# A change to a kernel

A Trainium2 kernel in raw Bass. Each change is traced through the code before it is run; then its result is given, and at the end why.

## The inputs

From the reference program:

~~~python
kernel_name = 'mk_gps_d2_gnn_r16_a26f34'
~~~

The reference program's inputs, by name, type and shape:

~~~text
x: float32 [3125, 256]
src: int32 [100000]
dst: int32 [100000]
edge_weight: float32 [100000]
L0_gnn_W_self: float32 [256, 256]
L0_gnn_W_neighbor: float32 [256, 256]
L0_gnn_bias: float32 [256]
L0_mix_W_qkv: float32 [256, 768]
L0_mix_b_qkv: float32 [768]
L0_mix_W_out: float32 [256, 256]
L0_mix_b_out: float32 [256]
L0_ffn_W1: float32 [256, 1024]
L0_ffn_b1: float32 [1024]
L0_ffn_Wg: float32 [1024, 8]
L0_ffn_bg: float32 [8]
L0_ffn_Wd: float32 [8, 1024, 256]
L0_ffn_bd: float32 [8, 256]
L1_gnn_weight: float32 [256, 256]
L1_gnn_bias: float32 [256]
L1_mix_Wq: float32 [256, 256]
L1_mix_bq: float32 [256]
L1_mix_Wk: float32 [256, 256]
L1_mix_bk: float32 [256]
L1_mix_Wv: float32 [256, 256]
L1_mix_bv: float32 [256]
L1_mix_Wo: float32 [256, 256]
L1_mix_bo: float32 [256]
L1_mix_W1: float32 [256, 1024]
L1_mix_b1: float32 [1024]
L1_mix_W2: float32 [1024, 256]
L1_mix_b2: float32 [256]
L1_mix_ln1_g: float32 [256]
L1_mix_ln1_b: float32 [256]
L1_mix_ln2_g: float32 [256]
L1_mix_ln2_b: float32 [256]
L1_ffn_Wg: float32 [256, 8]
L1_ffn_bg: float32 [8]
L1_ffn_W1: float32 [8, 256, 512]
L1_ffn_b1: float32 [8, 512]
L1_ffn_W2: float32 [8, 512, 256]
L1_ffn_b2: float32 [8, 256]
~~~

## The kernel

This version passes the check below. Parts that the changes do not touch are left out, as marked.

~~~python
import math
from contextlib import ExitStack
import concourse.bass as bass
from concourse import mybir
F32 = mybir.dt.float32
BF16 = mybir.dt.bfloat16
I32 = mybir.dt.int32
ALU = mybir.AluOpType
ACT = mybir.ActivationFunctionType
AX = mybir.AxisListType
N, E, D = 3125, 100000, 256
B = 125
NB = N // B
KC = D // 128
NT = E // B
TR, TC = 100, NT // 100
GS, GR = 8, 4
CH = GS * GR
NTP = NT + CH + 1
MAXT = NT - CH + 1
# ... lines 21 to 28 left out
NS = NB // G
HALVES = ((0, 3 * B), (3 * B, G * B))
PT = 2 * B
MAXP = -(-N // PT)
CAP = N + PT
# ... lines 34 to 41 stand in the diff
    eng.sem_clear(sem)
class Chain:
    def __init__(self, eng, sem):
        self.eng, self.sem, self.n = eng, sem, 0
# ... lines 46 to 49 left out
    def restart(self):
        if self.n:
            self.eng.sem_clear(self.sem)
        self.n = 0
def program(nc, a, out):
    ctx = ExitStack()
    with ctx:
        def sb(name, shape, dt=F32):
            return ctx.enter_context(nc.sbuf_tensor(name, shape, dt))
        def sem(name):
            return ctx.enter_context(nc.semaphore(name))
        def pair(name):
            return [sem(name + "0"), sem(name + "1")]
        banks = [ctx.enter_context(nc.psum_tensor(f"bank{i}", [128, 512], F32)) for i in range(8)]
        ps_agg, ps_kv = banks[0], banks[7]
# ... lines 65 to 70 left out
        agg_rows1 = nc.dram_tensor("agg_rows1", (N, D + 1), F32).ap()
# ... lines 72 to 80 left out
        base = sb("base", [B, NB])
        base_col = sb("base_col", [NB, 1])
        ones = sb("ones", [128, B])
# ... lines 84 to 90 left out
        dst_f = sb("dst_f", [B, NTP])
        w_f = sb("w_f", [B, NTP])
        src_i = sb("src_i", [B, NTP], I32)
        lo_tab = sb("lo_tab", [1, NB], I32)
        tail_n = sb("tail_n", [1, NB], I32)
        cum_tab = sb("cum_tab", [1, NB + 1], I32)
# ... lines 97 to 99 left out
        idx_tail = sb("idx_tail", [B, 1], I32)
        dst_cur = sb("dst_cur", [B, CH])
        w_cur = sb("w_cur", [B, CH])
        dst_tail = sb("dst_tail", [B, 1])
        w_tail = sb("w_tail", [B, 1])
        xg = sb("xg", [B, CH + 1, D + 1])
        oh = sb("oh", [B, CH + 1, B])
# ... lines 107 to 114 left out
        p_cur = sb("p_cur", [B, G])
# ... lines 116 to 148 left out
        def cut(at, n, parts=B):
# ... lines 150 to 166 left out
        y_big = xg[0:B, 0:NB, 0:D]
# ... lines 168 to 183 left out
        def scratch(rows, at, n):
            return xg[0:rows, at:at + n, :].rearrange("p a b -> p (a b)")
        e_i32 = [scratch(TR, 4 * i, 4)[:, 0:TC * B].bitcast(I32) for i in range(2)]
        e_f32 = [scratch(TR, 8 + 4 * i, 4)[:, 0:TC * B] for i in range(3)]
        dig_lo, dig_hi = (cut(2560 + i * (NT // 2), NT // 2).bitcast(BF16) for i in range(2))
        oh_lo = [cut(2560 + NT + i * (DT * B // 2), DT * B // 2).bitcast(BF16)
# ... lines 190 to 193 left out
        src_lo, src_hi = cut(2560 + NT, NT), cut(2560 + 2 * NT, NT)
        range_t = scratch(NB, 0, 16)
        t_min, t_max, t_msk, t_val, t_iot = (range_t[:, NT * i:NT * i + NT] for i in range(5))
# ... lines 197 to 209 left out
            sem(n) for n in ("gather_buffer_clear", "w_prep", "w_prep_ps", "w_prep2", "setup_done"))
        xg_full = [sem(f"rows_full{k}") for k in range(GR)]
        xg_free = [sem(f"rows_free{k}") for k in range(GR)]
# ... lines 213 to 220 stand in the diff
        h_act, h_dve, h_free = pair("hidden_ps_full"), pair("proj_ps_full"), pair("hidden_ps_free")
        y_dve, y_free = pair("y_ps_full"), pair("y_ps_free")
        ps_full = sem("ps_stage_full")
# ... lines 224 to 253 left out
        def rows(ap, s):
            return ap[ds(s * (G * B), G * B), :].rearrange("(i p) d -> p i d", p=B)
# ... lines 256 to 261 left out
        def pair_rows(ap, e, t):
            if isinstance(t, int):
                return ap[t * PT + e * CAP:t * PT + e * CAP + PT, :].rearrange("(i p) d -> p i d", p=B)
            return ap[ds(t * PT + e * CAP, PT), :].rearrange("(i p) d -> p i d", p=B)
        def loads(layer, e):
            return 16 * (2, 3)[layer] * (e // 2 + 1) + 16 * 2 * (E0 // 2) * layer
# ... lines 268 to 270 left out
        block = ctx.enter_context(nc.Block())
        @block.sync
        def _(sp):
# ... lines 274 to 276 left out
            def sorted_rows(layer):
                sp.wait_ge(routes_full, layer + 1)
# ... lines 279 to 282 left out
                sp.wait_ge(tails_stored, 16 * E0 * (layer + 1))
                sp.wait_ge((rowx_free, fout_free)[layer], 16)
                sp.wait_ge(scattered, 16 * (NB * (1, 3)[layer] + 1))
# ... lines 286 to 320 left out
            sp.dma_start(lo_tab[:, :], block_lo.rearrange("b o -> o b")).then_inc(blk_loaded, 16)
            sp.dma_start(tail_n[:, :], block_n.rearrange("b o -> o b")).then_inc(blk_loaded, 16)
# ... lines 323 to 331 left out
            with sp.Fori(0, NS) as s:
                take(sp, xa_used)
                sp.dma_start(x1, rows(a["x"], s)).then_inc(xa_in, 16)
                sp.dma_start(y, rows(feat0, s)).then_inc(xa_in, 16)
                take(sp, rowa_full)
                sp.dma_start(rows(rows_a, s), row_a).then_inc(rowa_free, 16)
# ... lines 338 to 343 left out
            with sp.Fori(0, NS) as s:
                take(sp, rowa_used)
                sp.dma_start(row_a, rows(rows_a, s)).then_inc(rowa_in, 16)
                take(sp, aggs_ready)
                sp.dma_start(agg_s[:, :, 0:D], rows(agg_rows0, s)).then_inc(rowa_in, 16)
                take(sp, rowx_full)
                sp.dma_start(rows(rows_x, s), x1).then_inc(rowx_free, 16)
            sorted_rows(0)
            for s in range(NS):
                sp.wait_ge(msg_full, s + 1)
                sp.dma_start(rows(feat1, s), msg[s % 2]).then_inc(msg_stored[s % 2], 16)
# ... lines 355 to 364 left out
            with sp.Fori(0, NS) as s:
                take(sp, q_full)
                sp.dma_start(rows(rows_b[:, 2 * D:3 * D], s), q1).then_inc(q_free, 16)
# ... lines 368 to 371 left out
            def nodes_in(s):
                take(sp, rowb_used)
                sp.dma_start(row_b, rows(rows_b, s)).then_inc(rowb_in, 16)
            def aggregates_in(s):
                take(sp, aggs_ready)
                take(sp, aggs_used)
                sp.dma_start(agg_s[:, :, :], rows(agg_rows1, s)).then_inc(aggs_in, 16)
            def result_out(s):
                take(sp, fout_full)
                sp.dma_start(rows(rows_x, s), f_out).then_inc(fout_free, 16)
# ... lines 382 to 389 left out
            def sum_step(s, j):
                if not (isinstance(s, int) and s < 2):
                    take(sp, sum_full[j])
                    sp.dma_start(rows(out, s - 2), sums[j][3]).then_inc(sum_free[j], 16)
                sp.dma_start(sums[j][0], rows(rows_x, s)).then_inc(sum_in[j], 16)
# ... lines 395 to 397 left out
            with sp.Fori(1, NS // 2) as p:
# ... lines 399 to 401 left out
            for j, s in ((1, NS - 2), (0, NS - 1)):
                take(sp, sum_full[j])
                sp.dma_start(rows(out, s), sums[j][3]).then_inc(sum_free[j], 16)
            for j in range(2):
                sp.wait_ge(sum_free[j], 16)
        @block.gpsimd
        def _(pool):
# ... lines 409 to 412 left out
            pool.memset(ones[:, :], 1.0)
            pool.memset(zeros[:, :], 0.0)
            pool.iota(next_col[:, :], [[1, 1]], base=1, channel_multiplier=1, allow_small_or_imprecise_dtypes=True)
            pool.iota(region[:, :], [[CAP, E0]], base=0, channel_multiplier=0, allow_small_or_imprecise_dtypes=True)
            pool.iota(pair_at[:, :], [[PT, MAXP]], base=0, channel_multiplier=0, allow_small_or_imprecise_dtypes=True)
            chain(pool.affine_select(out=ident[:, :], in_=ident[:, :], compare_op=ALU.not_equal, fill=1.0,
                                     base=0, pattern=[[-1, 128]], channel_multiplier=1))
            pool.iota(iota[:, :], [[1, B]], base=0, channel_multiplier=0, allow_small_or_imprecise_dtypes=True)
            pool.iota(base[:, :], [[B, NB]], base=0, channel_multiplier=0, allow_small_or_imprecise_dtypes=True)
            chain(pool.iota(base_col[:, :], [[1, 1]], base=0, channel_multiplier=B, allow_small_or_imprecise_dtypes=True))
            pool.memset(dst_f[:, NT:], -1.0)
            pool.memset(w_f[:, NT:], 0.0)
            chain(pool.memset(src_i[:, NT:], 0))
            chain.restart()
# ... lines 427 to 429 left out
            pool.iota(t_iot, [[1, NT]], base=0, channel_multiplier=0,
                      allow_small_or_imprecise_dtypes=True).then_inc(tile_iota, 1)
            take(pool, xg_clear)
            chain(pool.memset(xg[:, :, D:D + 1], 1.0))
            chain.restart()
            pool.wait_ge(feat0_stored, 80)
            pool.wait_ge(blk_loaded, 32)
            def indices(g):
                lo = pool.value_load(lo_tab[0:1, g % NB:g % NB + 1], min_val=0, max_val=NT - 1)
# ... lines 439 to 445 stand in the diff
                    take(pool, xg_free[k])
                    if k == GR - 1 and g + 1 < 2 * NB:
                        indices(g + 1)
                    for s in range(GS * k, GS * k + GS):
# ... lines 450 to 460 stand in the diff
                        bass.IndirectOffsetOnAxis(ap=idx_tail[:, 0:1], axis=0)).then_inc(tail_full, 16)
            def expert_w(layer, e):
                if layer or e >= 2:
                    take(pool, w_free[e % 2])
                full = w_full[e % 2]
                if layer == 0:
# ... lines 467 to 479 left out
            def collect(s, j, dsts):
                take(pool, got_used[j])
                n = len(dsts)
                chain(pool.tensor_copy(pos_get[j][:, 0:n, :], pos_tab[:, 0:n, ds(s * G, G)]))
                chain.restart()
# ... lines 485 to 510 left out
                pool.wait_ge(msg_stored[j], 16 * ((NS + 1 - j) // 2))
            for b in range(NB):
                gather(1, b, feat1)
# ... lines 514 to 520 stand in the diff
                expert_w(1, e)
            take(pool, sorted_done)
            with pool.Fori(0, NS // 2) as p:
# ... lines 524 to 526 left out
        @block.tensor
        def _(pe):
            def mm(o, w, r, first, last, check=True):
                return pe.matmul(o, w, r, start=first, stop=last, skip_group_check=not check)
            def zero(ps, cols, start, stop):
                return mm(ps[:, 0:cols], zero_w[:, :], zero_r[:, 0:cols], start, stop, False)
            def turn(ps, at, src, n=B):
                return pe.transpose(ps[:, at:at + n], src, ident[0:n, 0:n])
            def turn_rows(*srcs):
                for i in range(G):
                    take(pe, t_free[i % 2])
# ... lines 538 to 542 left out
                pe.wait_ge(t_full, i + 1)
                if i == G - 1:
                    pe.sem_clear(t_full)
# ... lines 546 to 552 stand in the diff
                if g >= 2:
                    pe.wait_ge(edge_ps_free, g - 1)
                ps = ps_h[g % 2]
# ... lines 556 to 567 left out
            for r in range(KC):
                for c in range(KC):
                    mm(ps_y[1][:, D * r:D * r + D], t4f[:, 128 * (KC * r + c):128 * (KC * r + c) + 128],
                       wo[:, c, :], c == 0, c == KC - 1)
            for c in range(KC):
# ... lines 573 to 599 stand in the diff
                    for t in range(DT):
                        last = mm(ps_kv[0:B, 0:NB], oh_lo[j][:, :, t], oh_hi[j][:, :, t], False, False, False)
                    last.then_inc(deg_free[j], 1)
            def hidden(w):
                for j in range(w.shape[2] // 128):
                    for half, (lo, hi) in enumerate(HALVES):
                        take(pe, h_free[half])
                        for c in range(KC):
                            last = mm(ps_h[half][:, 0:hi - lo], w[:, c, 128 * j:128 * j + 128], t4[:, c, lo:hi],
                                      c == 0, c == KC - 1)
                        last.then_inc(h_act[half], 1)
            def gates(lhs, n):
                take(pe, t_free[0])
                for i in range(G):
                    for j in range(n):
                        last = mm(ps_t[0][0:B, 8 * i:8 * i + 8], lhs(j, i), wg[:, j, :], j == 0, j == n - 1)
                last.then_inc(ps_full, 1)
            def ranks():
                take(pe, v_full)
                take(pe, t_free[0])
                for i in range(G):
                    o = ps_t[0][0:B, E0 * i:E0 * i + E0]
                    mm(o, upper[:, :], gate[:, i, :], True, i == 0)
                    for j in range(i):
                        mm(o, ones[0:B, :], gate[:, j, :], False, j == i - 1)
                for i in range(G):
                    last = mm(ps_t[0][0:B, E0 * G:E0 * G + E0], ones[0:B, :], gate[:, i, :], i == 0, i == G - 1)
                last.then_inc(ps_full, 1)
            def experts(layer, w1, w2, n):
                def turn_pair():
                    take(pe, xin_full, 16)
                    take(pe, t_free[0])
# ... lines 632 to 635 left out
                pe.wait_ge(routes_full, layer + 1)
                turn_pair()
                for e in range(E0):
                    trips = pe.value_load(pair_tab[0:1, e:e + 1], min_val=1, max_val=MAXP)
                    pe.wait_ge(w_full[e % 2], loads(layer, e))
                    with pe.Fori(0, trips):
                        take(pe, t_full)
                        for j in range(n):
                            take(pe, h_free[j % 2])
                            for c in range(KC):
                                last = mm(ps_h[j % 2][:, 0:PT], w1(e)[:, c, 128 * j:128 * j + 128], t4[:, c, 0:PT],
# ... lines 647 to 688 left out
            zero(ps_kv, 512, False, True).then_inc(sums_full, 1)
# ... lines 690 to 705 left out
            def layer0(s, more):
                def agg(i):
                    if i < more:
                        aggregate(s * AB + AA * NS + i, D, 0, 0)
                    if more:
                        degrees()
# ... lines 712 to 714 left out
                for i in range(G):
                    turned(i)
                    take(pe, y_free[i % 2])
                    for k, w in enumerate((wn, wn, kvo, kvo)):
                        last = mm(ps_y[i % 2][0:B, 0:D], at(k, i), w[:, k % 2, :], k == 0, k == 3)
                    last.then_inc(y_dve[i % 2], 1)
                agg(1)
# ... lines 722 to 725 left out
                hidden(w_h)
                agg(2)
                take(pe, ht_full[0])
                gates(lambda j, i: ht[:, j, B * i:B * i + B], J0)
                agg(3)
                ranks()
                if more:
                    degrees()
            def project1(s):
                pe.wait_ge(nodes_full, s + 1)
                turn_rows(n_big[:, G * s:G * s + G, :])
                for i in range(G):
                    turned(i)
                    take(pe, h_free[i % 2])
                    for c in range(KC):
                        last = mm(ps_h[i % 2][0:B, :], at(c, i), wqkv1[:, c, 0:512], c == 0, c == 1)
                    last.then_inc(h_dve[i % 2], 1)
                    take(pe, y_free[i % 2])
                    for c in range(KC):
                        last = mm(ps_y[i % 2][0:B, 0:D], at(c, i), wqkv1[:, c, 512:768], c == 0, c == 1)
                    last.then_inc(y_dve[i % 2], 1)
                aggregate(s, D + 1, 1, total)
                take(pe, phi_full)
                for i in range(G):
                    for c in range(KC):
                        last = mm(ps_kv[:, 129 * c:129 * c + 129], ek[:, i, D + 128 * c:D + 128 * c + 128], v1[:, i, c, :],
                                  False, False, False)
                last.then_inc(k4_used, 1)
            with pe.Fori(0, NS - 2) as s:
# ... lines 755 to 757 left out
            zero(ps_kv, NB, False, True).then_inc(deg_ps_full, 1)
            experts(0, lambda e: w_h, lambda e: wd_sb[e % 2], J0)
            zero(ps_kv, 258, True, False)
            total = pe.value_load(cum_tab[0:1, NB:NB + 1], min_val=NB, max_val=MAXT * NB)
# ... lines 762 to 773 stand in the diff
                    turned(i)
                    take(pe, h_free[i % 2])
# ... lines 776 to 782 stand in the diff
                    turned(i)
                    take(pe, y_free[i % 2])
# ... lines 785 to 807 stand in the diff
                    turned(i)
                    take(pe, y_free[i % 2])
# ... lines 810 to 826 stand in the diff
            chain = Chain(act, act_s)
            def copy_turned(n):
                for i in range(G):
# ... lines 830 to 832 left out
                    act.sem_inc(t_free[i % 2], 1)
                    act.sem_inc(t_full, 1)
                chain.restart()
# ... lines 836 to 841 left out
            def units(slot, n, b, func):
                for j in range(n):
                    for half, (lo, hi) in enumerate(HALVES):
                        take(act, h_act[half])
                        last = act.activation(ht[:, slot + j, lo:hi], ps_h[half][:, 0:hi - lo], func, bias=b(j))
                        if j < n - 1 or half == 0:
                            last.then_inc(h_free[half], 1)
                chain(last)
                act.sem_inc(h_free[1], 1)
                act.sem_inc(ht_full[slot // 4], 1)
                chain.restart()
            def keep_aggregate(b, ap):
                cols = ap.shape[1]
                take(act, agg_full)
                take(act, aggt_free, 16)
                chain(act.activation(agg_t[:, 0:cols], ps_agg[0:B, 0:cols], ACT.Copy))
                act.sem_inc(agg_free, 1)
                act.dma_start(ap[ds(b * B, B), :], agg_t[:, 0:cols]).then_inc(aggt_free, 16)
                chain.restart()
            def step_ready():
                take(act, aggt_free, 16)
                act.sem_inc(aggt_free, 16)
                act.sem_inc(aggs_ready, 1)
            def experts(layer, n, b):
                def copy_pair():
# ... lines 867 to 870 left out
                    act.sem_inc(t_free[0], 1)
                    act.sem_inc(t_full, 1)
                act.wait_ge(routes_full, layer + 1)
# ... lines 874 to 876 left out
                for e in range(E0):
                    trips = act.value_load(pair_tab[0:1, e:e + 1], min_val=1, max_val=MAXP)
                    first = act.value_load(before_tab[0:1, e:e + 1], min_val=e, max_val=ALLP - E0 + e)
                    with act.Fori(0, trips) as t:
                        for j in range(n):
                            take(act, h_act[j % 2])
                            last = act.activation(ht[:, j, 0:PT], ps_h[j % 2][:, 0:PT], ACT.Gelu, bias=b(e, j))
                            if j < n - 1:
                                last.then_inc(h_free[j % 2], 1)
                        chain(last)
                        act.sem_inc(ht_full[0], 1)
                        act.sem_inc(h_free[(n - 1) % 2], 1)
                        copy_pair()
                        take(act, yout_full)
                        pair = nc.s_assert_within(act.snap(first + t), 0, ALLP - 1,
                                                  skip_runtime_bounds_check_because="ALLP pairs hold all rows")
# ... lines 893 to 897 left out
            with act.Fori(0, NS) as s:
# ... lines 899 to 910 left out
                chain.restart()
                take(act, act_in)
                act.activation(ek[:, :, D:2 * D], ek[:, :, 0:D], ACT.Square).then_inc(k4_full, 1)
                for i in range(AA):
                    keep_aggregate(s * AA + i, agg_rows0)
            step_ready()
            root(st2[:, 0:2])
            act.wait_ge(l_b1, 16)
            def layer0(s, more):
                def agg(i):
                    if i < more:
                        keep_aggregate(s * AB + AA * NS + i, agg_rows0)
                agg(0)
                copy_turned(4)
                root(sd[:, :])
                agg(1)
                if more == AB:
                    step_ready()
                copy_turned(2)
                units(0, J0, lambda j: b1_col[:, j:j + 1], ACT.Gelu)
                agg(2)
                exp(lt[:, :, :])
                agg(3)
                if 0 < more < AB:
                    step_ready()
            def project1(s):
# ... lines 937 to 941 left out
                keep_aggregate(s, agg_rows1)
            with act.Fori(0, NS - 2) as s:
# ... lines 944 to 946 left out
            root(inv_out[:, :])
            experts(0, J0, lambda e, j: b1_col[:, j:j + 1])
            with act.Fori(0, NS):
# ... lines 950 to 987 stand in the diff
            chain = Chain(dve, dve_s)
            ts, tt, stt = dve.tensor_scalar, dve.tensor_tensor, dve.scalar_tensor_tensor
            def root():
# ... lines 991 to 1009 left out
            def norm(dst, src, g=None, beta=None):
                norm_sums(src)
                norm_rows(dst, src, g, beta)
            def norm_rows(dst, src, g=None, beta=None):
                chain(ts(sd[:, :], mv[:, :, 1], LN_EPS, None, ALU.add))
                root()
                chain(dve.reciprocal(rs[:, :], sd[:, :]))
                for i in range(G):
                    last = ts(dst[:, i, :], src[:, i, :], mv[:, i, 0:1], rs[:, i:i + 1], ALU.subtract, ALU.mult)
                chain(last)
                if g is not None:
# ... lines 1021 to 1023 left out
            ts(upper[:, :], iota[0:B, :], next_col[:, 0:1], None, ALU.is_ge)
# ... lines 1025 to 1064 left out
            chain(ts(t_msk, t_max, base_col[:, 0:1], None, ALU.is_ge))
            chain(ts(t_min, t_min, base_col[:, 0:1], float(B), ALU.subtract, ALU.is_lt))
# ... lines 1067 to 1069 left out
            chain(ts(t_msk, t_msk, -10000.0, 10000.0, ALU.mult, ALU.add))
            chain(tt(t_val, t_val, t_msk, ALU.add))
            chain(dve.tensor_reduce(blk[:, 0:1], t_val, AX.X, ALU.min))
            chain(ts(blk[:, 2:3], blk[:, 0:1], 9000.0, None, ALU.is_lt))
            chain(tt(blk[:, 0:1], blk[:, 0:1], blk[:, 2:3], ALU.mult))
            chain(tt(blk[:, 1:2], blk[:, 1:2], blk[:, 0:1], ALU.subtract))
            chain(ts(blk[:, 1:2], blk[:, 1:2], 1.0 - CH, 1.0, ALU.add, ALU.max))
            chain(dve.tensor_copy(blk_i[:, 0:2], blk[:, 0:2]))
            dve.sem_inc(blk_full, 1)
            chain.restart()
# ... lines 1080 to 1082 left out
            chain(dve.tensor_copy(n_f[:, :], tail_n[:, :]))
            chain(dve.tensor_tensor_scan(cum_f[:, 1:NB + 1], ones[0:1, 0:NB], n_f[:, :], 0.0, ALU.mult, ALU.add))
            chain(dve.tensor_copy(cum_tab[:, :], cum_f[:, :]))
# ... lines 1086 to 1090 left out
            chain(ts(st4, st4, 1.0 / D, None, ALU.mult))
            chain(tt(wq4, wq4, st4.unsqueeze(3).to_broadcast([128, KC, 2, D]), ALU.subtract))
            bq2 = bias0[:, 0:512].rearrange("p (h n) -> p h n", h=2)
            chain(dve.tensor_reduce(st[:, 0, 0:2], bq2, AX.X, ALU.add))
            chain(ts(st[:, 0, 0:2], st[:, 0, 0:2], 1.0 / D, None, ALU.mult))
            chain(tt(bq2, bq2, st[:, 0, 0:2].unsqueeze(2).to_broadcast([B, 2, D]), ALU.subtract))
            take(dve, w_prep_ps)
            for c in range(KC):
                ts(bv_rows[:, c, :], ones[:, :], b1_col[:, c:c + 1], None, ALU.mult)
# ... lines 1100 to 1105 left out
            chain(tt(bias0[:, 3 * D:], bias0[:, 3 * D:], b_tmp, ALU.add))
            chain.restart()
            chain(dve.memset(st2[:, :], 0.0))
# ... lines 1109 to 1121 stand in the diff
                            last = ts(oh[:, s, :], iota[:, :], dst_cur[:, s:s + 1], w_cur[:, s:s + 1],
                                      ALU.is_equal, ALU.mult)
                        else:
                            last = ts(oh[:, s, :], iota[:, :], dst_cur[:, s:s + 1], None, ALU.is_equal)
                    last.then_inc(oh_full[k], 1)
                chain.restart()
            def tails(b, weighted):
                lo = dve.value_load(lo_tab[0:1, ds(b, 1)], min_val=0, max_val=NT - 1)
                n = dve.value_load(tail_n[0:1, ds(b, 1)], min_val=1, max_val=MAXT)
                chain.restart()
# ... lines 1132 to 1138 stand in the diff
                    if weighted:
                        ts(oh[:, CH, :], iota[:, :], dst_tail[:, 0:1], w_tail[:, 0:1],
                           ALU.is_equal, ALU.mult).then_inc(tail_oh_full, 1)
                    else:
                        ts(oh[:, CH, :], iota[:, :], dst_tail[:, 0:1], None, ALU.is_equal).then_inc(tail_oh_full, 1)
                    chain.restart()
# ... lines 1145 to 1153 left out
            with dve.Fori(0, NS) as s:
                take(dve, xa_in, 32)
                dve.sem_inc(v_full, 1)
                onehots(s * AA, True)
                for i in range(G):
                    take(dve, h_dve[i % 2])
                    tt(row_b[:, i, 0:512], ps_h[i % 2][0:B, :], bias0[:, 0:512], ALU.add).then_inc(h_free[i % 2], 1)
# ... lines 1161 to 1165 left out
                    if i < G - 1:
                        last.then_inc(y_free[i % 2], 1)
                chain(last)
                dve.sem_inc(y_free[0], 1)
                dve.sem_inc(act_in, 1)
                chain(tt(row_a[:, :, 0:D], row_a[:, :, 0:D], x1, ALU.add))
                tails(s * AA, True)
                take(dve, act_out)
                chain(ts(st[:, 4:6, :], st[:, 0:2, :], 1e-7, None, ALU.add))
                chain(dve.reciprocal(st[:, 6:8, :], st[:, 4:6, :]))
                chain(tt(st[:, 8, :], st[:, 6, :], st[:, 3, :], ALU.mult))
                chain(ts(st[:, 9, :], st[:, 8, :], 1e-12, None, ALU.max))
                chain(dve.reciprocal(st[:, 10, :], st[:, 9, :]))
                chain(tt(st[:, 11, :], st[:, 10, :], st[:, 6, :], ALU.mult))
                for i in range(G):
                    last = ts(ek[:, i, 0:D], row_b[:, i, D:2 * D], st[:, 7, i:i + 1], None, ALU.mult)
# ... lines 1182 to 1190 left out
                dve.sem_inc(t_free[0], 1)
# ... lines 1192 to 1207 left out
            dve.sem_inc(y_free[0], 1)
# ... lines 1209 to 1211 left out
            dve.sem_inc(y_free[1], 1)
# ... lines 1213 to 1234 left out
            def positions(s, masks):
# ... lines 1236 to 1239 left out
                dve.sem_inc(t_free[0], 1)
# ... lines 1241 to 1271 left out
            def experts(layer):
                for e in range(E0):
                    trips = dve.value_load(pair_tab[0:1, e:e + 1], min_val=1, max_val=MAXP)
                    dve.wait_ge(w_full[e % 2], loads(layer, e))
                    chain.restart()
                    with dve.Fori(0, trips):
                        take(dve, yout_free, 16)
                        for i in range(2):
                            take(dve, y_dve[i])
                            last = tt(y_out[:, i, :], ps_y[i][0:B, 0:D], be[:, e % 2, :], ALU.add)
                            if i == 0:
                                last.then_inc(y_free[0], 1)
                        chain(last)
                        dve.sem_inc(y_free[1], 1)
# ... lines 1286 to 1291 left out
            def layer0(s, more):
                def hots(i):
                    if 0 < i < more or i == AB == more:
                        onehots(s * AB + AA * NS + i, True)
                    if 0 < i < more:
                        tails(s * AB + AA * NS + i, True)
# ... lines 1298 to 1313 left out
                dve.wait_ge(scattered, landed if isinstance(s, int) else dve.snap(landed))
# ... lines 1315 to 1323 left out
                dve.sem_inc(t_free[0], 1)
# ... lines 1325 to 1342 left out
            def nodes1(s):
                at = slice(G * s, G * s + G)
# ... lines 1345 to 1351 left out
                norm(n, h)
# ... lines 1353 to 1355 left out
                iv = inv_out[:, at].unsqueeze(2).to_broadcast([B, G, D])
                chain(tt(msg[s % 2], n, iv, ALU.mult))
                dve.sem_inc(msg_full, 1)
                chain.restart()
            def project1(s):
                take(dve, k4_used)
                dve.memset(v1[:, :, :, 128:129], 1.0)
                for i in range(G):
                    take(dve, h_dve[i % 2])
                    tt(row_a[:, i, :], ps_h[i % 2][0:B, :], bias1[:, 0:512], ALU.add).then_inc(h_free[i % 2], 1)
# ... lines 1366 to 1368 left out
                    if i < G - 1:
                        last.then_inc(y_free[i % 2], 1)
                chain(last)
                dve.sem_inc(y_free[0], 1)
                for n in (1, 0):
                    chain(ts(ek[:, :, D * n:D * n + D], row_a[:, :, D * n:D * n + D], 0.0, None, ALU.min))
# ... lines 1375 to 1384 left out
                chain.restart()
                tails(s, False)
                onehots(s + 1, False)
            onehots(AA * NS, True)
            with dve.Fori(0, NS - 2) as s:
                layer0(s, AB)
            layer0(NS - 2, AB - 1)
            layer0(NS - 1, 0)
            take(dve, deg_ps_full)
            chain(ts(inv_out[:, :], ps_kv[0:B, 0:NB], 1.0, None, ALU.max))
# ... lines 1395 to 1405 stand in the diff
            with dve.Fori(0, NS) as s:
                project1(s)
            take(dve, k4_used)
# ... lines 1409 to 1414 left out
            for h in range(4):
                p = slice(DH * h, DH * h + DH)
                kv = ps_kv[p, 0:258].rearrange("p (c n) -> p c n", c=KC)
                dve.tensor_copy(kvd[p, :, DH * h:DH * h + DH], kv[:, :, DH * h:DH * h + DH])
# ... lines 1419 to 1437 stand in the diff
                    chain(ts(lt[:, i, :].rearrange("p (c h) -> p c h", c=KC), num[:, :, 128:132], 1e-6, None, ALU.add))
                    chain(dve.reciprocal(lt[:, i, :], lt[:, i, :]))
                    for c in range(KC):
                        last = tt(y[:, i, 128 * c:128 * c + 128].rearrange("p (h n) -> p h n", h=4),
                                  num[:, c, 0:128].rearrange("p (h n) -> p h n", h=4),
                                  lt[:, i, 4 * c:4 * c + 4].unsqueeze(2).to_broadcast([B, 4, DH]), ALU.mult)
                    if i < G - 1:
                        last.then_inc(h_free[i % 2], 1)
# ... lines 1446 to 1469 stand in the diff
                chain(dve.reciprocal(rs[:, :], sd[:, :]))
                for i in range(G):
# ... lines 1472 to 1477 stand in the diff
                dve.wait_ge(scattered, landed if isinstance(s, int) else dve.snap(landed))
                chain(ts(row_a[:, :, D:2 * D], row_a[:, :, 0:D], 0.0, None, ALU.min))
                dve.sem_inc(act_in, 1)
                take(dve, act_out)
                chain(stt(out=row_a[:, :, 0:D], in0=row_a[:, :, 0:D], scalar=0.0, in1=row_a[:, :, D:2 * D],
                          op0=ALU.max, op1=ALU.add))
                take(dve, fout_free, 16)
                chain(stt(out=f_out, in0=row_a[:, :, 0:D], scalar=-1.0, in1=x1, op0=ALU.add, op1=ALU.add))
# ... lines 1486 to 1491 stand in the diff
                dve.sem_inc(t_free[0], 1)
                first_max(lg[:, :, :], lt[:, :, :])
                chain(stt(out=lg[:, :, :], in0=lt[:, :, :], scalar=-3.0e38, in1=lg[:, :, :], op0=ALU.mult, op1=ALU.add))
# ... lines 1495 to 1510 stand in the diff
            for j in range(2):
                dve.sem_inc(got_used[j], 1)
            def sum_step(p, j, first, last):
                resid, one, two, o = sums[j]
                take(dve, sum_in[j], 16)
                if not first:
                    take(dve, sum_free[j], 16)
                landed = (p + 1) * (32 * G)
                dve.wait_ge(got[j], landed if isinstance(p, int) else dve.snap(landed))
# ... lines 1520 to 1524 left out
                chain.restart()
            for j in range(2):
                sum_step(0, j, True, False)
            with dve.Fori(1, NS // 2) as p:
# ... lines 1529 to 1550 left out
~~~

## The check

Each version is built for the chip and then run in the instruction-level simulator with its race detector on. The run must end, and the outputs must be finite and agree with the reference within bounds. A version can fail by a data race, a semaphore race, a deadlock, NaN or inf, wrong values, a read of memory that it has not written, or a refusal by the build. The simulator fills memory that was never written with NaN and refuses most reads of bytes that still belong to an earlier tile.

## Change 1, to the kernel above

~~~diff
--- before.py
+++ after.py
@@ -34,8 +34,13 @@
 ALLP = 2 * N // PT + E0
 DT = 20
 AA, AB = 2, 4
-MIX, MIX_LAST = (1, 2, 3), (0, 1, 2, 3)
-AP = len(MIX) + 1
+AP = 4
+ALL = tuple(range(GR))
+LO, HI = ALL[:GR // 2], ALL[GR // 2:]
+MID = {"rows": ((0, LO),), "heads": ((0, HI),), "norm": ((1, LO),), "hidden": ((1, HI),),
+       "aggs": ((2, ALL),), "elu": ((3, LO),), "ranks": ((3, HI),)}
+LAST = {"heads": ((0, ALL),), "norm": ((1, ALL),), "hidden": ((2, ALL),)}
+NQ, NL = NS + 1, 3
 ds = bass.ds
 def take(eng, sem, n=1):
     eng.wait_ge(sem, n)
@@ -213,8 +218,7 @@
         oh_full = [sem(f"onehot_full{k}") for k in range(GR)]
         oh_free = [sem(f"onehot_free{k}") for k in range(GR)]
         idx_full, tail_idx = sem("indices_full"), sem("tail_index_full")
-        tail_full, tail_free = sem("tail_rows_full"), sem("tail_rows_free")
-        tail_oh_full, tail_oh_free = sem("tail_onehot_full"), sem("tail_onehot_free")
+        tail_full, tail_free, tail_oh_full = sem("tail_rows_full"), sem("tail_free"), sem("tail_onehot_full")
         pool_s = sem("pool_steps")
         agg_full, agg_free = sem("agg_ps_full"), sem("agg_ps_free")
         t_act, t_free = pair("turned_ps_full"), pair("turned_ps_free")
@@ -439,7 +443,6 @@
                 pool.tensor_copy(idx_cur[g % 2][:, :], src_i[:, ds(lo, CH)]).then_inc(idx_full, 1)
             def gather(layer, b, feat):
                 g = layer * NB + b
-                lo = pool.value_load(lo_tab[0:1, b:b + 1], min_val=0, max_val=NT - 1)
                 n = pool.value_load(tail_n[0:1, b:b + 1], min_val=1, max_val=MAXT)
                 take(pool, idx_full)
                 for k in range(GR):
@@ -450,11 +453,7 @@
                         pool.indirect_dma_start(
                             xg[:, s, 0:D], None, feat,
                             bass.IndirectOffsetOnAxis(ap=idx_cur[g % 2][:, s:s + 1], axis=0)).then_inc(xg_full[k], 16)
-                with pool.Fori(0, n) as c:
-                    at = nc.s_assert_within(pool.snap(lo + c + CH), 0, NTP - 1,
-                                            skip_runtime_bounds_check_because="a block's last tile lies inside the table")
-                    take(pool, tail_free)
-                    pool.tensor_copy(idx_tail[:, :], src_i[:, ds(at, 1)]).then_inc(tail_idx, 1)
+                with pool.Fori(0, n):
                     take(pool, tail_idx)
                     pool.indirect_dma_start(
                         xg[:, CH, 0:D], None, feat,
@@ -514,7 +513,7 @@
                 if b == NS:
                     for e in range(2):
                         expert_w(1, e)
-                if b >= NS + AP + 1 and (b - NS - 1) % AP == 0:
+                if b > NQ + AP and (b - NQ - 1) % AP == 0:
                     scatter(2, row_a[:, :, D:2 * D])
             scatter(2, row_a[:, :, D:2 * D])
             for e in range(2, E1):
@@ -546,7 +545,7 @@
             def at(k, i):
                 return t4[:, k, B * i:B * i + B]
             pe.wait_ge(const_full, 1)
-            for s in xg_free + oh_free + [tail_free, tail_oh_free, agg_free] + t_free + h_free + y_free:
+            for s in xg_free + oh_free + [tail_free, agg_free] + t_free + h_free + y_free:
                 pe.sem_inc(s, 1)
             take(pe, edge_f_full)
             for g in range(6):
@@ -573,27 +572,29 @@
                 last = mm(ps_t[0][0:B, 0:D], bv_rows[:, c, :], wo[:, c, :], c == 0, c == KC - 1)
             last.then_inc(w_prep_ps, 1)
             take(pe, setup_done)
-            def aggregate(b, cols, layer, before):
-                first = pe.value_load(cum_tab[0:1, ds(b, 1)], min_val=0, max_val=MAXT * NB)
-                n = pe.value_load(tail_n[0:1, ds(b, 1)], min_val=1, max_val=MAXT)
+            def aggregate(b, cols, layer, before, groups=ALL):
                 landed = (b + layer * NB + 1) * (16 * GS)
                 landed = landed if isinstance(landed, int) else pe.snap(landed)
-                take(pe, agg_free)
-                for k in range(GR):
+                if groups[0] == 0:
+                    take(pe, agg_free)
+                for k in groups:
                     take(pe, oh_full[k])
                     pe.wait_ge(xg_full[k], landed)
                     for s in range(GS * k, GS * k + GS):
                         last = mm(ps_agg[0:B, 0:cols], oh[:, s, :], xg[:, s, 0:cols], s == 0, False, False)
-                        if k and s == GS * k:
+                        if k > groups[0] and s == GS * k:
                             last.then_inc(oh_free[k - 1], 1)
                     last.then_inc(xg_free[k], 1)
-                with pe.Fori(0, n) as c:
-                    take(pe, tail_oh_full)
-                    pe.wait_ge(tail_full, pe.snap((before + first + c + 1) * 16))
-                    mm(ps_agg[0:B, 0:cols], oh[:, CH, :], xg[:, CH, 0:cols], False, False, False).then_inc(tail_free, 1)
-                    zero(ps_agg, cols, False, False).then_inc(tail_oh_free, 1)
-                zero(ps_agg, cols, False, False).then_inc(oh_free[GR - 1], 1)
-                zero(ps_agg, cols, False, True).then_inc(agg_full, 1)
+                if groups[-1] == GR - 1:
+                    first = pe.value_load(cum_tab[0:1, ds(b, 1)], min_val=0, max_val=MAXT * NB)
+                    n = pe.value_load(tail_n[0:1, ds(b, 1)], min_val=1, max_val=MAXT)
+                    with pe.Fori(0, n) as c:
+                        take(pe, tail_oh_full)
+                        pe.wait_ge(tail_full, pe.snap((before + first + c + 1) * 16))
+                        mm(ps_agg[0:B, 0:cols], oh[:, CH, :], xg[:, CH, 0:cols], False, False, False).then_inc(tail_free, 1)
+                zero(ps_agg, cols, False, False).then_inc(oh_free[groups[-1]], 1)
+                if groups[-1] == GR - 1:
+                    zero(ps_agg, cols, False, True).then_inc(agg_full, 1)
             def degrees():
                 for j in range(2):
                     take(pe, deg_full[j])
@@ -762,12 +763,13 @@
             for s in range(NS):
                 project1(s)
             zero(ps_kv, 258, False, True).then_inc(sums_full, 1)
+            aggregate(NS, D + 1, 1, total)
             pe.wait_ge(l_c, 16 * 7)
-            def mixer(b, stages):
-                def agg(i):
-                    if i in stages:
-                        aggregate(b + stages.index(i), D + 1, 1, total)
-                agg(0)
+            def beside(stage, b, plan):
+                for j, groups in plan.get(stage, ()):
+                    aggregate(b + j, D + 1, 1, total, groups)
+            def mixer(b, plan):
+                beside("rows", b, plan)
                 take(pe, v_full)
                 turn_rows(row_b[:, :, 2 * D:3 * D])
                 for i in range(G):
@@ -776,7 +778,7 @@
                     for c in range(KC):
                         last = mm(ps_h[i % 2][0:B, 132 * c:132 * c + 132], at(c, i), kvd[:, c, :], True, True)
                     last.then_inc(h_dve[i % 2], 1)
-                agg(1)
+                beside("heads", b, plan)
                 take(pe, v_full)
                 turn_rows(y)
                 for i in range(G):
@@ -785,23 +787,21 @@
                     for c in range(KC):
                         last = mm(ps_y[i % 2][0:B, 0:D], at(c, i), wo[:, c, :], c == 0, c == 1)
                     last.then_inc(y_dve[i % 2], 1)
-                agg(2)
+                beside("norm", b, plan)
                 take(pe, v_full)
                 turn_rows(x1)
                 for i in range(G):
                     turned(i)
                 hidden(w_h)
-                agg(3)
+                beside("hidden", b, plan)
                 take(pe, ht_full[0])
                 for i in range(G):
                     take(pe, y_free[i % 2])
                     for j in range(JF):
                         last = mm(ps_y[i % 2][0:B, 0:D], ht[:, j, B * i:B * i + B], w2m[:, j, :], j == 0, j == JF - 1)
                     last.then_inc(y_dve[i % 2], 1)
-                agg(4)
-            def graph(b, n):
-                if n:
-                    aggregate(b, D + 1, 1, total)
+            def graph(b, plan):
+                beside("aggs", b, plan)
                 take(pe, v_full)
                 turn_rows(agg_s)
                 for i in range(G):
@@ -810,17 +810,19 @@
                     for c in range(KC):
                         last = mm(ps_y[i % 2][0:B, 0:D], at(c, i), wn[:, c, :], c == 0, c == 1)
                     last.then_inc(y_dve[i % 2], 1)
+                beside("elu", b, plan)
                 take(pe, v_full)
                 turn_rows(row_a[:, :, D:2 * D])
                 for i in range(G):
                     turned(i)
                 gates(lambda j, i: at(j, i), KC)
+                beside("ranks", b, plan)
                 ranks()
             with pe.Fori(0, NS - 1) as p:
-                mixer(p * AP + NS, MIX)
-                graph(p * AP + (NS + len(MIX)), 1)
-            mixer(NB - len(MIX_LAST), MIX_LAST)
-            graph(NB, 0)
+                mixer(p * AP + NQ, MID)
+                graph(p * AP + NQ, MID)
+            mixer(NB - NL, LAST)
+            graph(NB - NL, LAST)
             experts(1, lambda e: w1e_sb[e % 2], lambda e: w2e_sb[e % 2], J1)
         @block.scalar
         def _(act):
@@ -950,38 +952,39 @@
                 root(sd[:, :])
             with act.Fori(0, NS) as s:
                 project1(s)
+            keep_aggregate(NS, agg_rows1)
             act.wait_ge(l_c, 16 * 7)
             act.wait_ge(l_l1, 16 * 7)
-            def mixer(b, stages):
-                def agg(i):
-                    if i in stages:
-                        keep_aggregate(b + stages.index(i), agg_rows1)
-                agg(0)
+            def beside(stage, b, plan):
+                for j, groups in plan.get(stage, ()):
+                    if groups[-1] == GR - 1:
+                        keep_aggregate(b + j, agg_rows1)
+            def mixer(b, plan):
+                beside("rows", b, plan)
                 copy_turned(2)
-                agg(1)
+                beside("heads", b, plan)
                 copy_turned(2)
                 root(sd[:, :])
-                agg(2)
+                beside("norm", b, plan)
                 copy_turned(2)
                 units(0, JF, lambda j: b1_col[:, j:j + 1], ACT.Relu)
-                agg(3)
+                beside("hidden", b, plan)
+                step_ready()
                 root(sd[:, :])
-                agg(4)
-            def graph(b, n):
+            def graph(b, plan):
                 root(sd[:, :])
-                if n:
-                    keep_aggregate(b, agg_rows1)
+                beside("aggs", b, plan)
                 copy_turned(2)
                 exp(row_a[:, :, D:2 * D])
                 root(sd[:, :])
+                beside("elu", b, plan)
                 copy_turned(2)
+                beside("ranks", b, plan)
             with act.Fori(0, NS - 1) as p:
-                mixer(p * AP + NS, MIX)
-                step_ready()
-                graph(p * AP + (NS + len(MIX)), 1)
-            mixer(NB - len(MIX_LAST), MIX_LAST)
-            step_ready()
-            graph(NB, 0)
+                mixer(p * AP + NQ, MID)
+                graph(p * AP + NQ, MID)
+            mixer(NB - NL, LAST)
+            graph(NB - NL, LAST)
             experts(1, J1, lambda e, j: b1e_col[:, e, j:j + 1])
         @block.vector
         def _(dve):
@@ -1109,13 +1112,14 @@
             dve.sem_inc(setup_done, 1)
             dve.sem_inc(xa_used, 1)
             chain.restart()
-            def onehots(b, weighted):
-                lo = dve.value_load(lo_tab[0:1, ds(b, 1)], min_val=0, max_val=NT - 1)
+            def onehots(b, weighted, groups=ALL):
                 chain.restart()
-                if weighted:
-                    dve.tensor_copy(w_cur[:, :], w_f[:, ds(lo, CH)])
-                chain(ts(dst_cur[:, :], dst_f[:, ds(lo, CH)], base[:, ds(b, 1)], None, ALU.subtract))
-                for k in range(GR):
+                if groups[0] == 0:
+                    lo = dve.value_load(lo_tab[0:1, ds(b, 1)], min_val=0, max_val=NT - 1)
+                    if weighted:
+                        dve.tensor_copy(w_cur[:, :], w_f[:, ds(lo, CH)])
+                    chain(ts(dst_cur[:, :], dst_f[:, ds(lo, CH)], base[:, ds(b, 1)], None, ALU.subtract))
+                for k in groups:
                     take(dve, oh_free[k])
                     for s in range(GS * k, GS * k + GS):
                         if weighted:
@@ -1132,7 +1136,8 @@
                 with dve.Fori(0, n) as c:
                     at = nc.s_assert_within(dve.snap(lo + c + CH), 0, NTP - 1,
                                             skip_runtime_bounds_check_because="a block's last tile lies inside the table")
-                    take(dve, tail_oh_free)
+                    take(dve, tail_free)
+                    dve.tensor_copy(idx_tail[:, :], src_i[:, ds(at, 1)]).then_inc(tail_idx, 1)
                     if weighted:
                         dve.tensor_copy(w_tail[:, :], w_f[:, ds(at, 1)])
                     chain(ts(dst_tail[:, :], dst_f[:, ds(at, 1)], base[:, ds(b, 1)], None, ALU.subtract))
@@ -1395,11 +1400,11 @@
             root()
             chain(dve.reciprocal(inv_out[:, :], inv_out[:, :]))
             routes(1)
+            onehots(0, False)
             experts(0)
             dve.sem_inc(k4_used, 1)
             for s in range(NS):
                 nodes1(s)
-            onehots(0, False)
             dve.wait_ge(nodes_stored, 32)
             for j in range(2):
                 dve.wait_ge(msg_stored[j], 16 * ((NS + 1 - j) // 2))
@@ -1419,19 +1424,22 @@
                 last = dve.tensor_copy(kvd[p, :, 128 + h:129 + h], kv[:, :, 128:129])
             chain(last)
             chain.restart()
+            tails(NS, False)
+            onehots(NQ, False)
+            chain(dve.tensor_copy(p_cur[:, 0:1], ones[0:B, 0:1]))
+            chain.restart()
             dve.wait_ge(l_c, 16 * 7)
             dve.wait_ge(l_bc, 16 * 7)
-            def mixer(b, stages, more):
-                def hots(i):
-                    if i in stages[1:]:
-                        onehots(b + stages.index(i), False)
-                    if i in stages:
-                        tails(b + stages.index(i), False)
-                    if more and i == stages[-1] + 1:
-                        onehots(b + len(stages), False)
-                hots(0)
+            def beside(stage, b, plan):
+                for j, groups in plan.get(stage, ()):
+                    if groups[-1] == GR - 1:
+                        tails(b + j, False)
+                    if plan is MID or j < NL - 1:
+                        onehots(b + j + 1, False, groups)
+            def mixer(b, plan):
                 take(dve, rowb_in, 16)
                 dve.sem_inc(v_full, 1)
+                beside("rows", b, plan)
                 for i in range(G):
                     take(dve, h_dve[i % 2])
                     num = ps_h[i % 2][0:B, 0:264].rearrange("p (c n) -> p c n", c=KC)
@@ -1446,24 +1454,22 @@
                 chain(last)
                 dve.sem_inc(h_free[0], 1)
                 dve.sem_inc(v_full, 1)
-                hots(1)
+                beside("heads", b, plan)
                 each(lambda i: tt(x1[:, i, :], ps_y[i % 2][0:B, 0:D], row_b[:, i, D:2 * D], ALU.add), y_dve, y_free)
                 chain(tt(x1, x1, across(bc[:, 1, :]), ALU.add))
-                hots(2)
                 norm(x1, x1, bc[:, 3, :], bc[:, 4, :])
                 dve.sem_inc(v_full, 1)
-                hots(3)
+                beside("norm", b, plan)
+                beside("hidden", b, plan)
                 each(lambda i: tt(y[:, i, :], ps_y[i % 2][0:B, 0:D], x1[:, i, :], ALU.add), y_dve, y_free)
                 chain(tt(y, y, across(bc[:, 2, :]), ALU.add))
-                hots(4)
                 norm(y, y, bc[:, 5, :], bc[:, 6, :])
                 chain(tt(x1, y, row_b[:, :, 0:D], ALU.add))
                 dve.sem_inc(rowb_used, 1)
-                hots(5)
                 chain.restart()
-            def graph(s, b, n):
-                if n:
-                    tails(b, False)
+            def graph(s, b, plan):
+                for j, groups in plan.get("aggs", ()):
+                    tails(b + j, False)
                 take(dve, aggs_in, 16)
                 chain(ts(sd[:, :], agg_s[:, :, D], 1.0, None, ALU.max))
                 root()
@@ -1472,6 +1478,8 @@
                     last = ts(agg_s[:, i, 0:D], agg_s[:, i, 0:D], rs[:, i:i + 1], None, ALU.mult)
                 chain(last)
                 dve.sem_inc(v_full, 1)
+                for j, groups in plan.get("aggs", ()):
+                    onehots(b + j + 1, False, groups)
                 each(lambda i: tt(row_a[:, i, 0:D], ps_y[i % 2][0:B, 0:D], bc[:, 0, :], ALU.add), y_dve, y_free)
                 dve.sem_inc(aggs_used, 1)
                 landed = s * (32 * G) + 16 * (NB + 1)
@@ -1486,6 +1494,7 @@
                 dve.sem_inc(fout_full, 1)
                 norm(row_a[:, :, D:2 * D], f_out)
                 dve.sem_inc(v_full, 1)
+                beside("elu", b, plan)
                 take(dve, ps_full)
                 pg = ps_t[0][0:B, 0:8 * G].rearrange("p (i e) -> p i e", i=G)
                 chain(tt(lg[:, :, :], pg, bg_bc[:, :].unsqueeze(1).to_broadcast([B, G, 8]), ALU.add))
@@ -1495,16 +1504,15 @@
                 first_max(lg[:, :, :], lu[:, :, :])
                 chain(tt(gate[:, :, :], lt[:, :, :], lu[:, :, :], ALU.add))
                 dve.sem_inc(v_full, 1)
+                beside("ranks", b, plan)
                 positions(s, (lt[:, :, :], lu[:, :, :]))
-                if n:
-                    onehots(b + n, False)
                 chain.restart()
             dve.sem_inc(aggs_used, 1)
             with dve.Fori(0, NS - 1) as p:
-                mixer(p * AP + NS, MIX, True)
-                graph(p, p * AP + (NS + len(MIX)), 1)
-            mixer(NB - len(MIX_LAST), MIX_LAST, False)
-            graph(NS - 1, NB, 0)
+                mixer(p * AP + NQ, MID)
+                graph(p, p * AP + NQ, MID)
+            mixer(NB - NL, LAST)
+            graph(NS - 1, NB - NL, LAST)
             routes(2)
             experts(1)
             dve.sem_inc(rowx_used, 1)
~~~

### Trace

1. Hunks in order.
- Constants: `MIX` goes; plans `MID`, `LAST` and `NQ, NL = NS + 1, 3` come, with `AP` still 4.
- Semaphores: `tail_oh_free` goes; `tail_free` now covers the rows, the one-hot and the index.
- gpsimd: the copy into `idx_tail` leaves; only `take(pool, tail_idx)` remains. The scatter condition moves by one block.
- tensor: `aggregate` takes `groups`; it touches `ps_agg` (bank 0), `xg`, `oh`, `oh_free`, `xg_free` and `agg_full`. An extra `aggregate(NS, ...)` appears; `beside` replaces `agg`.
- scalar: an extra `keep_aggregate(NS, agg_rows1)`; `step_ready()` moves into `mixer`.
- vector: `onehots` takes groups, `tails` writes `idx_tail`, `onehots(0, False)` moves before `experts(0)`, `tails(NS)`, `onehots(NQ)` and a write of `p_cur[:, 0:1]` are added.

2. Which sizes hold? N = 3125 and B = 125 give NB = 25. G's line is left out; `HALVES` ending at `G * B` with five-row shapes and `AA, AB = 2, 4` fit G = 5: layer 0 counts 2·5 + 4·3 + 3 = 25 blocks. So NS = 5, NQ = 6 and GR = 4, with LO = (0, 1) and HI = (2, 3).

3. Is every layer 1 block aggregated once, in order? `project1` does 0..4 and `aggregate(NS, ...)` does 5. Trip p has b = 6 + 4p: p = 0 does 6, 7 in the mixer and 8, 9 in the graph; p = 2 does 14..17; p = 3 does 18..21. `mixer(NB - NL, LAST)` does 22, 23, 24, and `LAST` has no graph stage. The scalar side stores under `groups[-1] == GR - 1`, once per block, in the same order.

4. Are the one-hots made for the same list? `project1(4)` makes 5; `onehots(NQ)` makes 6. In a trip, rows and heads make b+1 (LO, HI), norm and hidden make b+2, the graph's aggs part makes b+3, elu and ranks make b+4. At p = 3 the last is 22. In `LAST`, `j < NL - 1` makes 23 and 24 and stops. No surplus fill is left over.

5. Does a split group free its buffers properly? LO: the first matmul of k = 1 increments `oh_free[0]`, the trailing `zero` increments `oh_free[1]`. HI: `k > groups[0]` skips k = 2, k = 3 frees 2, and the `zero` after the tails frees 3. Each semaphore gets one increment per block. PE matmuls complete in program order, by the Trainium skill's TensorE page, so the following instruction's increment covers the earlier read.

6. Does the accumulation survive the split? `s == 0` starts only in group 0, and HI adds later. Matmuls in between write other tensors; `ps_agg = banks[0]`, and the Trainium skill's PSUM page limits the clearing to the bank written. Where `ps_h`, `ps_y` and `ps_t` sit is left out, but they were already live beside aggregates with the same bank. `agg_full` comes only with the final `zero`, so the scalar engine reads no half-finished sum. `agg_free` is taken only for group 0.

7. Does `dst_cur` last from LO to HI? It is written under `groups[0] == 0`, chained, and nothing between writes it: `tails` writes `dst_tail`. A HI call only reads it, after `take(dve, oh_free[k])`.

8. The tail handshake. The vector engine does `take(dve, tail_free)`, writes `idx_tail` with `tail_idx`, then writes `oh[:, CH]` with `tail_oh_full`. gpsimd takes `tail_idx` and gathers into `xg[:, CH]` with `tail_full`. PE takes `tail_oh_full`, waits on `tail_full` and multiplies with `tail_free`. A second trip's index write therefore follows the matmul, which follows the landed gather, so the gather no longer reads `idx_tail`. The initial 1 comes from PE's `sem_inc` list. Each take precedes the next increment through that ring. Does losing `tail_oh_free` uncover anything? The same matmul reads both operands, so one completion covers both.

9. Is `src_i` ready for the vector engine? Its writer is left out; the pads are memset by gpsimd beside those of `dst_f` and `w_f`, which this engine already read at the same columns. Indices below 3125 are exact through fp32. The copy is SBUF to SBUF on `[B, 1]`, legal.

10. Can gpsimd, now waiting for `tails(b)`, block something `tails(b)` needs? In layer 1 scatters follow gathers 11, 15, 19, 23 and the loop's end: five. Scatter 0 follows gather 11, whose tails run in trip 1's hidden stage, after `positions(0)`. The vector engine first waits on `scattered` for scatter 0 in trip 1's graph, after `tails(12)`. Gather 12 follows scatter 0, which needs nothing later. Trip 3: scatter 3 after gather 23, in `LAST`'s norm stage, then gather 24 for hidden; the graph waits afterwards. No cycle. In layer 0 the scatter placement and part of `layer0` are left out. The old ring tied gpsimd to `tails(b)` too wherever a block has two tails; a one-tail block is newly tied, and the unseen lines decide that.

11. Is an aggregate stored before it is loaded? `step_ready` follows hidden, when block 7 + 4p is stored; step p needs 5p + 4: 7 against 4, 11 against 9, 15 against 14, 19 against 19, then 24 against 24. It takes the last store's `aggt_free`, so block 19 has landed.

12. Stage order across engines. Rows: PE aggregates LO before `take(pe, v_full)`, while the vector engine sends `v_full` first and then waits on `oh_free`. Heads: PE runs HI after the head matmuls; the vector engine drains them, sends `v_full`, then runs `tails(b)`; scalar keeps the block after `copy_turned` and before turning `y`. Norm and hidden: scalar's `units` precede the keep, PE's `hidden(w_h)` precedes HI, and the vector engine runs both stages after its norm's root was served. Ranks: `gates` gives `ps_full`, the vector engine sends `v_full`, then tails, and PE reaches `ranks()` after HI. Aggs: `tails(b+2)` comes before `aggs_in`, and `step_ready` already ran. Every wait has an earlier supplier.

13. `onehots(0, False)` before `experts(0)`: layer 0's last aggregate already gave `oh_free`, and PE takes `oh_full` only in `project1`. Whether anything in between aliases `oh` is left out; the printed `cut` views belong to setup and degrees, and `scratch` lies in `xg`.

14. What does setting `p_cur[:, 0:1]` to one do? Its shape `[B, G]` is one entry per row of a step, not a running count per expert; a fresh write in each `positions` is expected, but that is a guess, as those lines are left out. The layer 0 scatters that might read it finished before the loads in `sorted_rows(0)` and hence before the matmuls of `experts(0)`. The copy acts as a chained end marker.

15. Weighing. Block lists, semaphore counts and the tail ring agree on every trip. The riskiest new access is the vector engine's write of `idx_tail`, closed by `take(dve, tail_free)` behind the matmul that waits on `tail_full`. Residual doubt lies in layer 0's scatter placement, the reuse of `p_cur` and aliasing in the unseen lines. The forecast is that the version passes.

Verdict before the run: it passes the check (chance of passing: 75 in 100).

### Result

The version passed the check. It also gave the right result on a Trainium2 chip.

## Why change 1 passed

A near version produced NaN or inf:

~~~text
NonfiniteError: agg_rows1 has 32125 nan elements, 20%
~~~

From that version to this one (the hunks that bear on the fault; 4 others are left out):

~~~diff
--- before.py
+++ after.py
@@ -40,5 +40,6 @@
 MID = {"rows": ((0, LO),), "heads": ((0, HI),), "norm": ((1, LO),), "hidden": ((1, HI),),
        "aggs": ((2, ALL),), "elu": ((3, LO),), "ranks": ((3, HI),)}
-LAST = {"rows": ((0, ALL),), "heads": ((1, ALL),), "norm": ((2, ALL),), "hidden": ((3, ALL),)}
+LAST = {"heads": ((0, ALL),), "norm": ((1, ALL),), "hidden": ((2, ALL),)}
+NQ, NL = NS + 1, 3
 ds = bass.ds
 def take(eng, sem, n=1):
@@ -763,4 +764,5 @@
                 project1(s)
             zero(ps_kv, 258, False, True).then_inc(sums_full, 1)
+            aggregate(NS, D + 1, 1, total)
             pe.wait_ge(l_c, 16 * 7)
             def beside(stage, b, plan):
@@ -818,8 +820,8 @@
                 ranks()
             with pe.Fori(0, NS - 1) as p:
-                mixer(p * AP + NS, MID)
-                graph(p * AP + NS, MID)
-            mixer(NB - AP, LAST)
-            graph(NB - AP, LAST)
+                mixer(p * AP + NQ, MID)
+                graph(p * AP + NQ, MID)
+            mixer(NB - NL, LAST)
+            graph(NB - NL, LAST)
             experts(1, lambda e: w1e_sb[e % 2], lambda e: w2e_sb[e % 2], J1)
         @block.scalar
@@ -951,4 +953,5 @@
             with act.Fori(0, NS) as s:
                 project1(s)
+            keep_aggregate(NS, agg_rows1)
             act.wait_ge(l_c, 16 * 7)
             act.wait_ge(l_l1, 16 * 7)
@@ -979,8 +982,8 @@
                 beside("ranks", b, plan)
             with act.Fori(0, NS - 1) as p:
-                mixer(p * AP + NS, MID)
-                graph(p * AP + NS, MID)
-            mixer(NB - AP, LAST)
-            graph(NB - AP, LAST)
+                mixer(p * AP + NQ, MID)
+                graph(p * AP + NQ, MID)
+            mixer(NB - NL, LAST)
+            graph(NB - NL, LAST)
             experts(1, J1, lambda e, j: b1e_col[:, e, j:j + 1])
         @block.vector
~~~

The tightest place is `step_ready()` after `beside("hidden", b, plan)` on the scalar engine. Step p loads `rows(agg_rows1, s)`, five blocks ending at 5p + 4. `MID` finishes two blocks in the mixer, at `heads` and `hidden`, so with b = p * AP + NQ the last one stored is 4p + 7: 7, 11, 15, 19 against 4, 9, 14, 19. The last trip has no slack. The extra `keep_aggregate(NS, agg_rows1)` together with `NQ = NS + 1` provides block 19. `LAST` stores 22, 23 and 24 before its `step_ready()`, against 24. `step_ready` also does `take(act, aggt_free, 16)`, so the last store has completed.

The near version began trips at p * AP + NS. Its mixers stored up to 4p + 6: 6, 10, 14, 18. At p = 3 `aggs_ready` went out with block 19 still to be kept, at `aggs` in the graph. The message fits: 125 rows of D + 1 = 257 columns is 32125 elements, and five blocks hold 160625, so one block is 20%. That the unwritten block is 19 is inferred from the code; the message names no block. The deciding rule, store before load, comes from the code, and NaN for never-written memory from the check.

The trace in hindsight. The forecast was right. Step 11 decided it: "19 against 19" is exactly the margin the near version missed, and its `aggt_free` reasoning closes the landing. Step 15 ranked the write of `idx_tail` as the riskiest access, though the count in step 11 had the least slack. Steps 10, 13 and 14 rested partly on left-out lines: the layer 0 scatter placement, aliasing of `oh` through unseen views, and the use of `p_cur`, where "a fresh write in each `positions` is expected" was a wrong guess: `positions` does not write `p_cur`. The simulator run and the chip run show these did no harm on the tested inputs; they do not show why.

To carry over. When a pipeline of stores is regrouped and its ready signal moves, compare for every trip, the last above all, the highest block stored before the signal with the highest block its reader loads.
